# A change to a kernel

A Trainium2 kernel in raw Bass. Each change is traced through the code before it is run; then its result is given, and at the end why.

## The inputs

From the reference program:

~~~python
kernel_name = 'mk_early_fusion_d4_tok_img1024_r4_2449fb'
~~~

The reference program's inputs, by name, type and shape:

~~~text
x: float32 [4, 3, 96, 96]
txt: float32 [4, 512, 256]
L0_tok_W: float32 [256, 768]
L0_tok_b: float32 [256]
L0_tok_cls_token: float32 [1, 1, 256]
L0_tok_pos_embedding: float32 [1, 37, 256]
L0_attn_W_qkv: float32 [3072, 256]
L0_attn_W_out: float32 [256, 512]
L0_ffn_weight: float32 [256, 256]
L0_ffn_bias: float32 [256]
L1_attn_w_qkv: float32 [256, 768]
L1_attn_b_qkv: float32 [768]
L1_attn_w_out: float32 [256, 256]
L1_attn_b_out: float32 [256]
L1_ffn_w_gate: float32 [1024, 256]
L1_ffn_w_up: float32 [1024, 256]
L1_ffn_w_down: float32 [256, 1024]
L2_attn_Wq: float32 [256, 256]
L2_attn_bq: float32 [256]
L2_attn_Wk: float32 [256, 256]
L2_attn_bk: float32 [256]
L2_attn_Wv: float32 [256, 256]
L2_attn_bv: float32 [256]
L2_attn_Wo: float32 [256, 256]
L2_attn_bo: float32 [256]
L2_ffn_w_gate: float32 [704, 256]
L2_ffn_w_up: float32 [704, 256]
L2_ffn_w_down: float32 [256, 704]
L3_attn_log_A_real: float32 [64]
L3_attn_log_A_imag: float32 [64]
L3_attn_B_w: float32 [128, 256]
L3_attn_C_w: float32 [256, 128]
L3_attn_D_w: float32 [256, 256]
L3_ffn_shared_up: float32 [1024, 256]
L3_ffn_shared_gate: float32 [1024, 256]
L3_ffn_shared_down: float32 [256, 1024]
L3_ffn_routed_up: float32 [7, 1024, 256]
L3_ffn_routed_gate: float32 [7, 1024, 256]
L3_ffn_routed_down: float32 [7, 256, 1024]
L3_ffn_router_w: float32 [7, 256]
~~~

## The kernel

This version passes the check below. Parts that the changes do not touch are left out, as marked.

~~~python
from contextlib import ExitStack
import concourse.bass as bass
from concourse import mybir
F32 = mybir.dt.float32
BF16 = mybir.dt.bfloat16
I32 = mybir.dt.int32
ALU = mybir.AluOpType
ACT = mybir.ActivationFunctionType
AX = mybir.AxisListType
B = 4
D = 256
KD = D // 128
# ... lines 13 to 15 left out
TP = 110
NJ = 5
SP = TP * NJ
NT = B * NJ
# ... lines 20 to 28 left out
        sb = lambda name, shape, dt=F32: ctx.enter_context(nc.sbuf_tensor(name, shape, dt))
# ... lines 30 to 42 left out
def stage_tokens(k):
# ... lines 44 to 46 left out
    with ExitStack() as ctx:
        sb = lambda name, shape, dt=F32: ctx.enter_context(nc.sbuf_tensor(name, shape, dt))
        sem = lambda name: k.semaphore(name)
# ... lines 50 to 54 left out
        ps = ctx.enter_context(nc.psum_tensor("tok_ps", [NP, B, BANK], F32))
# ... lines 56 to 101 left out
def emit_layernorm(k, dve, base, ln, b, tiles, ready=None):
    nc = k.nc
    n = 0
    def link(ins):
        nonlocal n
        n += 1
        ins.then_inc(ln.chain, 1)
        dve.wait_ge(ln.chain, base * LN_LINKS + n)
    for j in range(tiles):
        last = nc.vector.bn_stats(ln.stats[:, j], k.h[0:TP, b * tiles + j])
    link(last)
    me, se, mo, so = (ln.stats[:, :, i] for i in (1, 2, 4, 5))
    diff, mean, dev, var, rstd, half = (ln.small[:, i, 0:tiles] for i in range(6))
    nc.vector.tensor_tensor(diff, me, mo, ALU.subtract)
# ... lines 116 to 126 left out
    for j in range(tiles if ready is not None else 0):
        nc.vector.tensor_scalar(ln.xn[:, j], k.h[0:TP, b * tiles + j], mean[:, j:j + 1], rstd[:, j:j + 1],
                                ALU.subtract, ALU.mult).then_inc(ready, 1)
# ... lines 130 to 132 left out
class LayerNorm:
    def __init__(self, sb, sem, tiles, kept=None):
        self.stats = sb("ln_stats", [TP, tiles, 6])
        self.small = sb("ln_small", [TP, 6, tiles])
        self.xn = sb("ln_xn", [TP, kept or tiles, D])
        self.chain = sem("ln_chain")
def stage_attention0(k):
# ... lines 140 to 146 left out
    with ExitStack() as ctx:
        sb = lambda name, shape, dt=F32: ctx.enter_context(nc.sbuf_tensor("a0_" + name, shape, dt))
        sem = lambda name: k.semaphore("a0_" + name)
# ... lines 150 to 154 left out
        ln = LayerNorm(sb, sem, NJ)
# ... lines 156 to 175 left out
        ps = ctx.enter_context(nc.psum_tensor("a0_ps", [128, 8, BANK], F32))
# ... lines 177 to 189 left out
        pv_mm, o_norm, ct_ps, ct_done, out_mm, h_done = (
            sem(n) for n in ("pv_mm", "o_norm", "ct_ps", "ct_done", "out_mm", "h_done"))
# ... lines 192 to 247 left out
        def _(act):
# ... lines 249 to 254 left out
            with act.Fori(0, B) as b:
# ... lines 256 to 316 left out
                for j in range(NJ):
                    act.wait_ge(ct_ps, b * NJ + j + 1)
                    act.wait_ge(out_mm, b * NJ + j + 1)
# ... lines 320 to 338 left out
        def _(dve):
# ... lines 340 to 342 left out
            dve.sem_inc(h_done, 2)
            for w in range(NW):
                dve.wait_ge(w_hi, w + 1)
                nc.vector.scalar_tensor_tensor(wlo[:, :, w * INNER:(w + 1) * INNER], wstage[:],
                                               SCALE if w in (3, 4) else 1.0,
                                               whi[:, :, w * INNER:(w + 1) * INNER], ALU.mult, ALU.subtract
                                               ).then_inc(w_lo, 1)
            with dve.Fori(0, B) as b:
                emit_layernorm(k, dve, b, ln, b, NJ, xn_ready)
                dve.wait_ge(x_hi, b + 1)
                nc.vector.tensor_tensor(xlo[:, :, 0:4 * TP], ps[:, 0:4:2, 0:4 * TP], xhi[:, :, 0:4 * TP], ALU.subtract)
                nc.vector.tensor_tensor(xlo[:, :, 4 * TP:SP], ps[:, 1:4:2, 0:TP], xhi[:, :, 4 * TP:SP], ALU.subtract
                                        ).then_inc(x_lo, 1)
                with dve.Fori(0, NW) as w:
                    for u in range(4):
                        dve.wait_ge(proj_hi, (b * NW + w) * 4 + u + 1 + CREDIT)
                        q = 4 + u % 2 * 2
                        nc.vector.tensor_tensor(stg[:, u, 1].rearrange("p (a c) -> p a c", a=2),
                                                ps[:, q:q + 2, 0:HALF],
                                                stg[:, u, 0].rearrange("p (a c) -> p a c", a=2), ALU.subtract
# ... lines 363 to 368 left out
                def second(head, u, hp, step):
# ... lines 370 to 392 left out
                    if 0 <= step - 3 < NJ:
# ... lines 394 to 397 left out
                        nc.vector.tensor_scalar(ctxo[:, i, bass.ds(head * DH, DH)],
# ... lines 399 to 401 left out
                for j in range(NJ):
                    dve.wait_ge(out_mm, b * NJ + j + 1 + 2)
                    nc.vector.tensor_tensor(k.h[0:TP, b * NJ + j], k.h[0:TP, b * NJ + j], ps[0:TP, 2 + j % 2, 0:D],
                                            ALU.add).then_inc(h_done, 1)
        @block.tensor
        def _(pe):
            pe.sem_inc(tr_mm, 2)
            pe.sem_inc(pv_mm, 2)
            pe.sem_inc(out_mm, 2)
            pe.wait_ge(w_lo, NW)
            pe.wait_ge(wout_in, 32)
            with pe.Fori(0, B) as b:
                for j in range(NJ):
                    pe.wait_ge(xn_ready, b * NJ + j + 1)
                    for c in range(2):
                        q, col = (2 * c, j * TP) if j < 4 else (2 * c + 1, 0)
                        ins = nc.tensor.transpose(ps[:, q, col:col + TP], ln.xn[:, j, c * 128:(c + 1) * 128],
                                                  k.ident[0:TP, 0:TP])
                    ins.then_inc(xT_ps, 1)
                with pe.Fori(0, NW) as w:
                    pe.wait_ge(x_lo, b + 1)
                    for u in range(4):
# ... lines 424 to 426 left out
                        for c in range(2):
                            wh = whi[:, c, bass.ds(w * INNER + u * 128, 128)]
                            wl = wlo[:, c, bass.ds(w * INNER + u * 128, 128)]
# ... lines 430 to 445 left out
                def first(head, u, hp, j):
                    n = b * HEADS + head
                    ku, vu, qu, qc = mixed[u][:, 0], mixed[u][:, 1], double[u][:, 0], double[u][:, 1]
                    if j == 0:
                        pe.wait_ge(landed[u], (b * HP + hp + 1) * 96)
                        if isinstance(head, int) and head == 0:
# ... lines 452 to 476 left out
                def second(head, u, hp, step):
# ... lines 478 to 521 left out
                    if 0 <= step - 3 < NJ:
# ... lines 523 to 525 left out
                        for j in range(i + 1):
                            ins = nc.tensor.matmul(ps[0:TP, 7, 0:DH],
                                                   pT[:, i % 2, j], v[:, j, bass.ds(head * DH, DH)],
# ... lines 529 to 532 left out
                for j in range(NJ + 1):
# ... lines 534 to 540 left out
                    if j >= 1:
                        i = j - 1
                        pe.wait_ge(ct_done, b * NJ + i + 1)
                        pe.wait_ge(h_done, b * NJ + i + 1)
# ... lines 545 to 547 left out
                        ins.then_inc(out_mm, 1)
ROUND = 1.5 * 2.0 ** 23
def stage_ffn0(k):
# ... lines 551 to 553 left out
    with ExitStack() as ctx:
        sb = lambda n, shape, dt=F32: ctx.enter_context(nc.sbuf_tensor("f0_" + n, shape, dt))
        sem = lambda n: k.semaphore("f0_" + n)
        ln = LayerNorm(sb, sem, NT)
# ... lines 558 to 577 left out
        ps = ctx.enter_context(nc.psum_tensor("f0_ps", [128, 4, BANK], F32))
        w_in, w_abs, w_mean, link, x_max, x_all, scales = (
            sem(n) for n in ("w_in", "w_abs", "w_mean", "link", "x_max", "x_all", "scales"))
        shifted, quantised, transposed, xq_done, out_mm, scaled, h_done = (
            sem(n) for n in ("shifted", "quantised", "transposed", "xq_done", "out_mm", "scaled", "h_done"))
# ... lines 583 to 588 left out
        def _(pool):
            pool.wait_ge(w_abs, 1)
            nc.gpsimd.partition_all_reduce(wall[:], wsum[:], 128, bass.bass_isa.ReduceOp.add).then_inc(w_mean, 1)
            for i in range(2):
                pool.wait_ge(x_max, i + 1)
                nc.gpsimd.partition_all_reduce(xall[:, i:i + 1], xmax[:, i:i + 1], TP, bass.bass_isa.ReduceOp.max
                                               ).then_inc(x_all, 1)
        @block.vector
        def _(dve):
# ... lines 598 to 607 left out
            emit_layernorm(k, dve, 0, ln, 0, NT)
            TS, TT, STT = nc.vector.tensor_scalar, nc.vector.tensor_tensor, nc.vector.scalar_tensor_tensor
            mean, var, rstd = (ln.small[:, i] for i in (1, 3, 4))
            (dmax, sa, sb_, ah, al, bh, bl, pa, ra, p1, e1, p2, e2, res, pm, lowm, eq, g0, pg, eg, rg, pc, ec,
             scale) = (fine[:, i] for i in range(24))
            for j in range(NT):
                last = TS(ln.xn[:, j], k.h[0:TP, j], mean[:, j:j + 1], None, ALU.subtract)
            chained(last)
            chained(nc.vector.tensor_reduce(dmax, ln.xn[:], AX.X, ALU.max, apply_absolute_value=True))
            def split(a, t, high, low):
                chained(STT(t, a, 4097.0, a, ALU.mult, ALU.subtract))
                chained(STT(high, a, 4097.0, t, ALU.mult, ALU.subtract))
                chained(TT(low, a, high, ALU.subtract))
            def product(a, b, p, e):
# ... lines 622 to 625 left out
                chained(TT(ra, pa, p, ALU.subtract))
# ... lines 627 to 632 left out
            chained(TT(res, res, e2, ALU.subtract))
            chained(TT(e1, e1, var, ALU.mult))
            chained(TT(res, res, e1, ALU.subtract))
# ... lines 636 to 651 left out
            chained(nc.vector.scalar_tensor_tensor(wq[:], w[:], thr[:, 0:1], wneg[:], ALU.is_gt, ALU.subtract))
# ... lines 653 to 661 left out
            chained(TT(pg, pg, eg, ALU.subtract))
            chained(TS(eg, g0, xall[:, 1:2], None, ALU.mult))
            chained(TT(pg, pg, eg, ALU.subtract))
# ... lines 665 to 670 left out
            for g in range(NG + 1):
                if g < NG:
                    u = g % 2
                    for tile in range(GROUP):
                        j = g * GROUP + tile
                        ins = TS(t[:, u, tile * D:(tile + 1) * D], ln.xn[:, j], inv[:, j:j + 1], ROUND,
# ... lines 677 to 681 left out
                    nc.vector.tensor_scalar(q[:, u].rearrange("p t c -> p (t c)"), t[:, u], ROUND, None, ALU.subtract
                                            ).then_inc(quantised, 1)
                if g >= 1:
                    i = g - 1
                    u = i % 2
                    dve.wait_ge(out_mm, i + 1)
# ... lines 688 to 698 left out
                    ins.then_inc(h_done, 1)
        @block.scalar
        def _(act):
            for g in range(NG):
                act.wait_ge(transposed, g + 1)
                if g >= 2:
                    act.wait_ge(out_mm, g - 1)
# ... lines 706 to 708 left out
        def _(pe):
            for g in range(NG + 1):
                if g < NG:
                    pe.wait_ge(quantised, g + 1)
# ... lines 713 to 720 left out
                if g >= 1:
# ... lines 722 to 730 left out
                    ins.then_inc(out_mm, 1)
# ... lines 732 to 758 left out
def ahead(head, n):
    return not isinstance(head, int) or 0 <= head + n < 16
def stage_attention16(k, name, rope, causal):
# ... lines 762 to 768 left out
    with ExitStack() as ctx:
        sb = lambda n, shape, dt=F32: ctx.enter_context(nc.sbuf_tensor(f"{name}_{n}", shape, dt))
        sem = lambda n: k.semaphore(f"{name}_{n}")
        ln = LayerNorm(sb, sem, NT, NJ)
# ... lines 773 to 798 left out
        ps = ctx.enter_context(nc.psum_tensor(name + "_ps", [128, 8, BANK], F32))
# ... lines 800 to 810 left out
        v_set, ctx_in, ctx_norm, out_mm, h_done = (
            sem(n) for n in ("v_set", "ctx_in", "ctx_norm", "out_mm", "h_done"))
# ... lines 813 to 849 left out
        def _(pool):
# ... lines 851 to 855 left out
            with pool.Fori(0, B) as b:
                for m in range(4 + 1):
                    if m < 4:
                        pool.wait_ge(high, b * 4 + m + 1)
                        nc.gpsimd.tensor_tensor(rest[:, m % 2], feat[:, m % 2], stg[:, m % 2, 0], ALU.subtract
                                                ).then_inc(rested, 1)
                    if m >= 1:
                        i = m - 1
                        pool.wait_ge(middle, b * 4 + i + 1)
                        nc.gpsimd.tensor_tensor(stg[:, i % 2, 2], rest[:, i % 2], stg[:, i % 2, 1], ALU.subtract
                                                ).then_inc(low, 1)
        @block.scalar
        def _(act):
# ... lines 869 to 886 left out
            def batch(b):
                def rows(head):
                    act.wait_ge(m_mm, b * HEADS + head + 1)
                    slot = bass.ds(head, 1)
# ... lines 891 to 893 left out
                def step(head, u, pair):
# ... lines 895 to 905 left out
                    if isinstance(head, int) and head == HH:
                        restack(0)
                def take(pair):
                    n = b * HEADS + pair * 2
                    act.wait_ge(pv_mm, n + 2 + 2)
                    nc.scalar.copy(pairs[:, bass.ds(pair, 1)].rearrange("p o (a c) -> p (o a) c", a=2),
# ... lines 912 to 924 left out
        def _(dve):
            dve.sem_inc(h_done, 2)
# ... lines 927 to 935 left out
            emit_layernorm(k, dve, 0, ln, 0, NT)
            mean, rstd = ln.small[:, 1], ln.small[:, 4]
            with dve.Fori(0, B) as b:
                for j in range(NJ):
                    t = b * NJ + j
                    nc.vector.tensor_scalar(ln.xn[:, j], k.h[0:TP, t], mean[:, bass.ds(t, 1)], rstd[:, bass.ds(t, 1)],
                                            ALU.subtract, ALU.mult).then_inc(xn_ready, 1)
# ... lines 943 to 962 left out
            def batch(b):
# ... lines 964 to 970 left out
                def split(head, u):
# ... lines 972 to 975 left out
                    nc.vector.tensor_tensor(nr[:, u], nm[:, u], m3[:, u, :, 0], ALU.subtract).then_inc(m_link, 1)
# ... lines 977 to 979 left out
                    nc.vector.tensor_tensor(m3[:, u, :, 2], nr[:, u], m3[:, u, :, 1], ALU.subtract).then_inc(m_split, 1)
                def place(head, u):
                    dve.wait_ge(pv_mm, b * HEADS + head + 1)
                    nc.vector.tensor_scalar(vh[:, u, :, u], v[:, bass.ds(b * NJ, NJ), bass.ds(head * DH, DH)],
# ... lines 984 to 996 left out
                def step(head, u, pair):
# ... lines 998 to 1003 left out
                    if isinstance(head, int) and head == HH + 1:
                        normalise(0)
                def out():
                    normalise(1)
                    for j in range(NJ):
                        dve.wait_ge(out_mm, b * NJ + j + 1 + 2)
                        nc.vector.tensor_tensor(k.h[0:TP, b * NJ + j], k.h[0:TP, b * NJ + j],
                                                ps[0:TP, 2 + j % 2, 0:D], ALU.add).then_inc(h_done, 1)
# ... lines 1012 to 1014 left out
        def _(pe):
            pe.sem_inc(out_mm, 2)
# ... lines 1017 to 1019 left out
            with pe.Fori(0, B) as b:
                for j in range(NJ):
                    pe.wait_ge(xn_ready, b * NJ + j + 1)
                    for c in range(2):
                        q, col = (2 * c, j * TP) if j < 4 else (2 * c + 1, 0)
                        ins = nc.tensor.transpose(ps[:, q, col:col + TP], ln.xn[:, j, c * 128:(c + 1) * 128],
# ... lines 1026 to 1047 left out
            def batch(b):
# ... lines 1049 to 1063 left out
                def part(stack, head, rows, c0, width):
                    return stack[0:rows, bass.ds(head, 1), c0:c0 + width].rearrange("p o c -> p (o c)")
# ... lines 1066 to 1089 left out
                def values(head, u, j):
# ... lines 1091 to 1097 left out
                    for a in range(2):
                        c0, c1 = max(a * HALF, kstart(j)), (a + 1) * HALF
                        if c0 < c1:
                            last = j == NJ - 1 or kstart(j + 1) >= c1
                            ins = nc.tensor.matmul(ps[0:64, 6 + a, c0 - a * HALF:HALF],
                                                   vh[0:rows, u, j].rearrange("p a f -> p (a f)"),
                                                   pT[0:rows, u, j, c0:c1], start=(u == 0 and j == 0),
                                                   stop=(u == 1 and last), skip_group_check=True)
                    if j == NJ - 1:
                        ins.then_inc(pv_mm, 1)
                def start():
                    for i in range(NJ):
                        scores(0, i, 0 if i == 0 else None)
                    for i in range(NJ):
                        scores(1, i)
                    maxima(0, 0)
                def step(head, u, pair):
                    if isinstance(head, int) and head == 0:
                        pe.wait_ge(h_done, b * NJ + 2)
                    for i in range(NJ):
                        if ahead(head, 2):
                            scores(head + 2, i, 1 if isinstance(head, int) and head + 2 == HH and i == 0 else None)
                        key_major(head, u, i)
                        if ahead(head, -1):
                            values(head - 1, 1 - u, i)
                        if i == 1 and ahead(head, 1):
                            maxima(head + 1, 1 - u)
                    if isinstance(head, int) and head in (HH - 1, HEADS - 1):
                        pe.wait_ge(st_mm, (b * HEADS + head + 1) * NJ)
                        pe.sem_inc(used[head // HH], 1)
                def finish():
                    for i in range(NJ):
                        values(HEADS - 1, 1, i)
                def out():
                    pe.wait_ge(ctx_norm, (b + 1) * 2)
                    for j in range(NJ):
                        pe.wait_ge(h_done, b * NJ + j + 1)
                        to = ps[0:TP, 2 + j % 2, 0:D]
                        for c in range(2):
                            nc.tensor.matmul(to, ctxT[:, c, j * TP:(j + 1) * TP], wout[:, c], start=(c == 0),
                                             stop=False)
                        nc.tensor.matmul(to, ones1[:], bout[:], start=False, stop=True).then_inc(out_mm, 1)
                return start, step, finish, out
            over_batches(pe, batch)
def stage_attention1(k):
    stage_attention16(k, "a1", True, False)
def stage_attention2(k):
    stage_attention16(k, "a2", False, True)
def pipeline(eng, n, step):
    assert n % 2 == 0
    step(0, 0, True, False)
    with eng.Fori(0, (n - 2) // 2) as i:
        step(i * 2 + 1, 1, True, True)
        step(i * 2 + 2, 0, True, True)
    step(n - 1, 1, True, True)
    step(n, 0, False, True)
def stage_ffn1(k):
    nc = k.nc
    F = 1024
    KF = F // 128
    with ExitStack() as ctx:
        sb = lambda n, shape, dt=F32: ctx.enter_context(nc.sbuf_tensor("f1_" + n, shape, dt))
        sem = lambda n: k.semaphore("f1_" + n)
        ln = LayerNorm(sb, sem, NT)
        w = sb("w", [128, 3, 2 * F])
        wneg = sb("wneg", [128, 2 * F])
        wq = sb("wq", [128, 3, 2 * F], BF16)
        wpart = sb("wpart", [128, 3, 2 * F // 32])
        wsum = sb("wsum", [128, 3])
        wall = sb("wall", [128, 3])
        wmean = sb("wmean", [128, 3])
        wscale = sb("wscale", [128, 3])
        rmax = sb("rmax", [TP, NT])
        sx = sb("sx", [TP, NT])
# ... lines 1172 to 1178 stand in the diff
        gated = sb("gated", [TP, F])
        raw = sb("raw", [TP, 2, F])
        hq1 = sb("hq1", [TP, F])
        hq = sb("hq", [TP, 2, F], BF16)
        hT = sb("hT", [128, 2, KF, TP], BF16)
        sm = sb("sm", [TP, 2, 6])
        od = sb("od", [TP, 2])
        ps = ctx.enter_context(nc.psum_tensor("f1_ps", [128, 4, BANK], F32))
        psT = ctx.enter_context(nc.psum_tensor("f1_psT", [128, 2, 2 * BANK], BF16))
        pso = ctx.enter_context(nc.psum_tensor("f1_pso", [128, 2, BANK], F32))
        w_in = [sem(f"w_in{i}") for i in range(3)]
        w_abs, w_mean, link, xn_ready, w_done, scales = (
            sem(n) for n in ("w_abs", "w_mean", "link", "xn_ready", "w_done", "scales"))
        shifted, quantised, q_tr, xq_done, gu_mm, tanhed, products, chain, hq_done, h_tr, hT_done, out_mm, h_done = (
            sem(n) for n in ("shifted", "quantised", "q_tr", "xq_done", "gu_mm", "tanhed", "products", "chain",
                             "hq_done", "h_tr", "hT_done", "out_mm", "h_done"))
        block = ctx.enter_context(nc.Block())
        CHAIN = 9
        gate_w = wq[:, 0].rearrange("p (c n) -> p c n", c=2)
        up_w = wq[:, 1].rearrange("p (c n) -> p c n", c=2)
        down_w = wq[:, 2].rearrange("p (c n) -> p c n", c=KF)
        @block.sync
        def _(sp):
            for i, n in enumerate(("gate", "up", "down")):
                sp.dma_start(w[:, i].rearrange("p (c n) -> p c n", c=KF if i == 2 else 2),
                             k.ins["f1_" + n].rearrange("(c p) n -> p c n", p=128)).then_inc(w_in[i], 16)
        @block.gpsimd
        def _(pool):
            pool.wait_ge(w_abs, 3)
            nc.gpsimd.partition_all_reduce(wall[:], wsum[:], 128, bass.bass_isa.ReduceOp.add).then_inc(w_mean, 1)
        @block.vector
        def _(dve):
            links = 0
            def chained(ins):
                nonlocal links
                links += 1
                ins.then_inc(link, 1)
                dve.wait_ge(link, links)
            for i in range(3):
                dve.wait_ge(w_in[i], 16)
                chained(nc.vector.tensor_reduce(wpart[:, i], w[:, i].rearrange("p (a b) -> p a b", b=32), AX.X, ALU.add,
                                                apply_absolute_value=True))
                nc.vector.tensor_reduce(wsum[:, i:i + 1], wpart[:, i], AX.X, ALU.add).then_inc(w_abs, 1)
            emit_layernorm(k, dve, 0, ln, 0, NT, xn_ready)
            dve.wait_ge(xn_ready, NT)
            chained(nc.vector.tensor_reduce(rmax[:], ln.xn[:], AX.X, ALU.max, apply_absolute_value=True))
            chained(nc.vector.tensor_scalar(rmax[:], rmax[:], 1e-5, None, ALU.max))
            chained(nc.vector.reciprocal(sx[:], rmax[:]))
            nc.vector.tensor_scalar(sx[:], sx[:], 127.0, None, ALU.mult)
            dve.wait_ge(w_mean, 1)
            chained(nc.vector.tensor_scalar(wmean[:], wall[:], 1.0 / (D * F), 1e-5, ALU.mult, ALU.max))
            chained(nc.vector.reciprocal(wscale[:], wmean[:]))
            for i in range(3):
                chained(nc.vector.tensor_scalar(w[:, i], w[:, i], wscale[:, i:i + 1], None, ALU.mult))
                chained(nc.vector.tensor_scalar(wneg[:], w[:, i], -0.5, None, ALU.is_lt))
                chained(nc.vector.scalar_tensor_tensor(wq[:, i], w[:, i], 0.5, wneg[:], ALU.is_gt, ALU.subtract))
            chained(nc.vector.tensor_scalar(ag[:], rmax[:], wmean[0:TP, 0:1], 1.0 / 127.0, ALU.mult, ALU.mult))
            nc.vector.tensor_scalar(agh[:], ag[:], 0.5, None, ALU.mult)
            chained(nc.vector.tensor_scalar(cgu[:], rmax[:], wmean[0:TP, 1:2], 0.5 / 127.0, ALU.mult, ALU.mult))
            chained(nc.vector.tensor_tensor(cgu[:], cgu[:], ag[:], ALU.mult))
            dve.sem_inc(w_done, 1)
# ... lines 1240 to 1249 stand in the diff
                    n = 0
                    def link_tile(ins):
                        nonlocal n
# ... lines 1253 to 1258 stand in the diff
                                                             ps[0:TP, 0:2], ALU.add, ALU.mult))
                    nc.vector.tensor_tensor(raw[:, u].rearrange("p (a c) -> p a c", a=2),
                                            gated[:].rearrange("p (a c) -> p a c", a=2), ps[0:TP, 2:4], ALU.mult
                                            ).then_inc(products, 1)
                    dve.wait_ge(products, t + 1)
# ... lines 1264 to 1271 stand in the diff
                    link_tile(nc.vector.tensor_scalar(sm[:, u, 4:5], sm[:, u, 3:4], 127.0, c, ALU.mult, ALU.mult))
                    link_tile(nc.vector.tensor_scalar(od[:, u:u + 1], sm[:, u, 2:3], wmean[0:TP, 2:3], 1.0 / 127.0,
                                                      ALU.mult, ALU.mult))
                    link_tile(nc.vector.tensor_scalar(hq1[:], raw[:, u], sm[:, u, 4:5], ROUND, ALU.mult, ALU.add))
                    link_tile(nc.vector.tensor_scalar(hq[:, u], hq1[:], ROUND, None, ALU.subtract))
                    dve.sem_inc(hq_done, 1)
                    assert n == CHAIN
                if back:
                    i = t - 1
                    dve.wait_ge(out_mm, i + 1)
                    nc.vector.scalar_tensor_tensor(k.h[0:TP, i], pso[0:TP, 1 - u, 0:D], od[:, 1 - u:2 - u],
                                                   k.h[0:TP, i], ALU.mult, ALU.add).then_inc(h_done, 1)
            pipeline(dve, NT, step)
        @block.scalar
        def _(act):
            nc.scalar.preload_act_table(ACT.Exp)
            act.wait_ge(w_done, 1)
            def copy_x(t, u):
                act.wait_ge(q_tr, t + 1)
                nc.scalar.copy(xq[:, u].rearrange("p c i -> p (c i)"), psT[:, 0, 0:2 * TP]).then_inc(xq_done, 1)
            copy_x(0, 0)
            def step(t, u, front, back):
                if front:
                    act.wait_ge(gu_mm, t + 1)
                    nc.scalar.activation(th[:].rearrange("p (a c) -> p a c", a=2), ps[0:TP, 0:2], ACT.Tanh,
                                         scale=agh[:, bass.ds(t, 1)]).then_inc(tanhed, 1)
                    if not (isinstance(t, int) and t == NT - 1):
                        copy_x(t + 1, 1 - u)
                if back:
                    i = t - 1
                    act.wait_ge(h_tr, i + 1)
                    nc.scalar.copy(hT[:, 1 - u].rearrange("p c i -> p (c i)"), psT[:, 1, 0:KF * TP]
                                   ).then_inc(hT_done, 1)
            pipeline(act, NT, step)
        @block.tensor
        def _(pe):
            pe.wait_ge(w_done, 1)
            def turn_x(t, u):
                pe.wait_ge(quantised, t + 1)
                for c in range(2):
                    ins = nc.tensor.transpose(psT[:, 0, c * TP:(c + 1) * TP], q[:, u, c * 128:(c + 1) * 128],
                                              k.identb[0:TP, 0:TP])
                ins.then_inc(q_tr, 1)
            turn_x(0, 0)
            def step(t, u, front, back):
                if front:
                    pe.wait_ge(xq_done, t + 1)
                    if not (isinstance(t, int) and t == 0):
                        pe.wait_ge(products, t)
                    for i, wt in enumerate((gate_w, up_w)):
                        for a in range(2):
                            for c in range(2):
                                ins = nc.tensor.matmul(ps[0:TP, 2 * i + a], xq[:, u, c],
                                                       wt[:, c, a * 512:(a + 1) * 512], start=(c == 0), stop=(c == 1))
                    ins.then_inc(gu_mm, 1)
                    if not (isinstance(t, int) and t == NT - 1):
                        turn_x(t + 1, 1 - u)
                if back:
                    i = t - 1
                    v = 1 - u
                    pe.wait_ge(hq_done, i + 1)
                    pe.wait_ge(hT_done, i + 1)
                    for c in range(KF):
                        ins = nc.tensor.transpose(psT[:, 1, c * TP:(c + 1) * TP], hq[:, v, c * 128:(c + 1) * 128],
                                                  k.identb[0:TP, 0:TP])
                    ins.then_inc(h_tr, 1)
                    pe.wait_ge(hT_done, i + 2)
                    pe.wait_ge(h_done, i + 1)
                    for c in range(KF):
                        ins = nc.tensor.matmul(pso[0:TP, v, 0:D], hT[:, v, c], down_w[:, c], start=(c == 0),
                                               stop=(c == KF - 1))
                    ins.then_inc(out_mm, 1)
# ... lines 1344 to 1365 left out
def stage_ffn2(k):
    nc = k.nc
    F = 704
    KF = 6
# ... lines 1370 to 1373 left out
    with ExitStack() as ctx:
        sb = lambda n, shape, dt=F32: ctx.enter_context(nc.sbuf_tensor("f2_" + n, shape, dt))
        sem = lambda n: k.semaphore("f2_" + n)
        ln = LayerNorm(sb, sem, NT)
# ... lines 1378 to 1395 left out
        hh = sb("hh", [128, 2, KF, TP], BF16)
        hl = sb("hl", [128, 2, KF, TP], BF16)
        ps = ctx.enter_context(nc.psum_tensor("f2_ps", [128, 8, BANK], F32))
# ... lines 1399 to 1402 left out
        products, h_quant, h_tr, h_hi, h_lo, out_mm, h_done = (
            sem(n) for n in ("products", "h_quant", "h_tr", "h_hi", "h_lo", "out_mm", "h_done"))
# ... lines 1405 to 1433 left out
        def _(act):
# ... lines 1435 to 1443 left out
            def step(t, u, front, back):
                if front:
                    act.wait_ge(gu_mm, t + 1)
                    nc.scalar.activation(th[:].rearrange("p (a c) -> p a c", a=2), ps[0:TP, 0:2, 0:FH], ACT.Tanh,
                                         scale=0.5).then_inc(tanhed, 1)
                    if not (isinstance(t, int) and t == NT - 1):
                        copy_x(t + 1, 1 - u)
                if back:
                    i, v = t - 1, 1 - u
                    act.wait_ge(h_tr, i + 1)
                    nc.scalar.copy(hh[:, v, 0:4].rearrange("p c i -> p (c i)"), ps[:, 5, 0:4 * TP])
                    nc.scalar.copy(hh[:, v, 4], ps[:, 6, 0:TP])
                    nc.scalar.copy(hh[0:64, v, 5], ps[0:64, 6, TP:2 * TP]).then_inc(h_hi, 1)
            pipeline(act, NT, step)
        @block.vector
        def _(dve):
            wl = 0
            def w_link(ins):
                nonlocal wl
                wl += 1
                ins.then_inc(w_chain, 1)
                dve.wait_ge(w_chain, wl)
            def w_low(f):
                dve.wait_ge(w_hi, f + 1)
                for hi, lo, r, at in FILLS[f][2]:
                    nc.vector.tensor_tensor(lo, ps[0:r, f % 2, at], hi, ALU.subtract).then_inc(w_lo, 1)
            done = 0
            for n in range(LOADS):
                dve.wait_ge(w_in[n % 2], 16 * (n // 2 + 1))
                cols, rows = (HC, WR) if n < 4 else (2 * F, 128)
                x = (wbuf[0:rows, n % 2, 0:cols]).rearrange("p (b s) -> p b s", s=16)
                emit_fp4(k, w_link, x, x, wax[0:rows, 0:cols].rearrange("p (b s) -> p b s", s=16),
                         wc[0:rows, 0:cols].rearrange("p (b s) -> p b s", s=16), wsm, rows)
                dve.sem_inc(w_quant, 1)
                while done < len(FILLS) and FILLS[done][0] < n:
                    w_low(done)
                    done += 1
            emit_layernorm(k, dve, 0, ln, 0, NT, xn_ready)
            while done < len(FILLS):
                w_low(done)
                done += 1
            dve.wait_ge(xn_ready, NT)
            dve.sem_inc(h_done, 1)
            blocks = lambda t: t.rearrange("p (b s) -> p b s", s=16)
            def quant(base, x, out, w, between=None):
                n = 0
                def link(ins):
                    nonlocal n
                    n += 1
                    ins.then_inc(chain, 1)
                    dve.wait_ge(chain, base + n)
                    if n == 6 and between is not None:
                        between()
                emit_fp4(k, link, blocks(x), blocks(out), blocks(ax[:, 0:w]), blocks(cnt[:, 0:w]), sm, TP)
                assert n == FP4_LINKS, n
            def quant_x(t, u):
                quant((t * 2 - 1) * FP4_LINKS if not isinstance(t, int) or t else 0, ln.xn[:, t], xq[:, u], D)
                dve.sem_inc(x_quant, 1)
            def x_low(t, u):
                dve.wait_ge(x_hi, t + 1)
                nc.vector.tensor_tensor(xl[:, u].rearrange("p c i -> p (c i)"), ps[:, 4, 0:2 * TP],
                                        xh[:, u].rearrange("p c i -> p (c i)"), ALU.subtract).then_inc(x_lo, 1)
            quant_x(0, 0)
            x_low(0, 0)
            def step(t, u, front, back):
                if front:
                    last = isinstance(t, int) and t == NT - 1
                    two = lambda s: s.rearrange("p (a c) -> p a c", a=2)
                    dve.wait_ge(tanhed, t + 1)
                    nc.vector.scalar_tensor_tensor(two(gated[:]), two(th[:]), 1.0, ps[0:TP, 0:2, 0:FH],
                                                   ALU.add, ALU.mult).then_inc(products, 1)
                    dve.wait_ge(products, t * 2 + 1)
                    nc.vector.scalar_tensor_tensor(two(hm[:]), two(gated[:]), 0.5, ps[0:TP, 2:4, 0:FH],
                                                   ALU.mult, ALU.mult).then_inc(products, 1)
                    if not last:
# ... lines 1519 to 1536 stand in the diff
            for f, (n, parts, dests) in enumerate(FILLS):
                pe.wait_ge(w_quant, n + 1)
                if f >= 2:
                    pe.wait_ge(w_lo, f - 1)
                for t, c, r, cols in parts:
                    ins = nc.tensor.transpose(ps[0:cols, f % 2, t * r:(t + 1) * r],
                                              wview(n)[:, t, c * 128:c * 128 + cols], k.ident[0:r, 0:r])
                ins.then_inc(w_tr, 1)
            pe.wait_ge(w_lo, len(FILLS))
            def turn_x(t, u):
                pe.wait_ge(x_quant, t + 1)
                for c in range(2):
                    ins = nc.tensor.transpose(ps[:, 4, c * TP:(c + 1) * TP], xq[:, u, c * 128:(c + 1) * 128],
                                              k.ident[0:TP, 0:TP])
                ins.then_inc(x_tr, 1)
            turn_x(0, 0)
            def step(t, u, front, back):
                if front:
                    pe.wait_ge(x_lo, t + 1)
                    if not (isinstance(t, int) and t == 0):
                        pe.wait_ge(products, t * 2)
                    for i in range(2):
                        for a in range(2):
                            at = slice(a * FH, (a + 1) * FH)
                            for c in range(2):
                                for n, (x, w) in enumerate(((xh, guh), (xh, gul), (xl, guh))):
                                    ins = nc.tensor.matmul(ps[0:TP, 2 * i + a, 0:FH], x[:, u, c], w[:, c, i, at],
                                                           start=(c == 0 and n == 0), stop=(c == 1 and n == 2))
                    ins.then_inc(gu_mm, 1)
                    if not (isinstance(t, int) and t == NT - 1):
                        turn_x(t + 1, 1 - u)
                if back:
                    i, v = t - 1, 1 - u
                    pe.wait_ge(h_quant, i + 1)
                    for c in range(KF):
                        r = rows_of(c)
                        ins = nc.tensor.transpose(ps[0:r, 5 + c // 4, c % 4 * TP:(c % 4 + 1) * TP],
                                                  hq[:, v, c * 128:c * 128 + r], k.ident[0:TP, 0:TP])
                    ins.then_inc(h_tr, 1)
                    pe.wait_ge(h_lo, i + 1)
                    pe.wait_ge(h_done, i + 1)
                    for c in range(KF):
                        r = rows_of(c)
                        for n, (x, w) in enumerate(((hh, dh), (hh, dl), (hl, dh))):
                            ins = nc.tensor.matmul(ps[0:TP, 7, 0:D], x[0:r, v, c], w[0:r, c],
                                                   start=(c == 0 and n == 0), stop=(c == KF - 1 and n == 2))
                    ins.then_inc(out_mm, 1)
            pipeline(pe, NT, step)
def stage_ffn3(k):
    nc = k.nc
    E = 8
    R = 7
    F = 1024
    KF = F // 128
    TC = 4
    CH = TC * TP
    NC = NT // TC
    BE = NC * KF
    LAG = 2
    SLOTS = 4
    NW = 3
    with ExitStack() as ctx:
        sb = lambda n, shape, dt=F32: ctx.enter_context(nc.sbuf_tensor("f3_" + n, shape, dt))
        sem = lambda n: k.semaphore("f3_" + n)
        ln = LayerNorm(sb, sem, NT, 2)
        router = sb("router", [128, KD, R])
        xf = sb("xf", [128, 2, KD, TP])
        xhi = sb("xhi", [128, KD, NTOK], BF16)
        xlo = sb("xlo", [128, KD, NTOK], BF16)
        logit = sb("logit", [TP, NT, R])
        prob = sb("prob", [TP, NT, R])
        first = sb("first", [TP, NT, R])
# ... lines 1609 to 1621 left out
        ps = ctx.enter_context(nc.psum_tensor("f3_ps", [128, 8, BANK], F32))
# ... lines 1623 to 1626 left out
        gu_mm, tanhed, chain, products, alo_done, down_mm, h_done = (
            sem(n) for n in ("gu_mm", "tanhed", "chain", "products", "alo_done", "down_mm", "h_done"))
        block = ctx.enter_context(nc.Block())
        def experts(eng, step, last):
            with eng.Fori(0, E // 2) as pair:
# ... lines 1632 to 1635 left out
                last(pair)
# ... lines 1637 to 1646 left out
        def _(dve):
# ... lines 1648 to 1653 left out
            emit_layernorm(k, dve, 0, ln, 0, NT)
            dve.sem_inc(products, 2)
            dve.sem_inc(h_done, 1)
            dve.sem_inc(xlo_done, 2)
            mean, rstd = ln.small[:, 1], ln.small[:, 4]
            def normalise(t, u):
                nc.vector.tensor_scalar(ln.xn[:, u], k.h[0:TP, t], mean[:, bass.ds(t, 1)], rstd[:, bass.ds(t, 1)],
                                        ALU.subtract, ALU.mult).then_inc(xn_ready, 1)
            normalise(0, 0)
            def rest(t, u, front, back):
                if front:
                    if not (isinstance(t, int) and t == NT - 1):
                        normalise(t + 1, 1 - u)
                    dve.wait_ge(x_copied, t + 1 + 2)
                    cols = bass.ds(t * TP, TP)
                    nc.vector.tensor_tensor(xlo[:, :, cols], xf[:, u], xhi[:, :, cols], ALU.subtract
# ... lines 1670 to 1678 left out
            TT(logit[:], logit[:], over(best), ALU.subtract).then_inc(expd, 1)
# ... lines 1680 to 1699 left out
            def add_out(e, c):
                dve.wait_ge(down_mm, (e * NC + c + 1) * KF + SLOTS)
                for j in range(TC):
                    t = c * TC + j
                    ins = STT(k.h[0:TP, t], ps[0:TP, DOWN + j, 0:D],
                              share[:].rearrange("p e t -> p (e t)")[:, bass.ds(e * NT + t, 1)],
                              k.h[0:TP, t], ALU.mult, ALU.add)
                ins.then_inc(h_done, 1)
            def step(e, p, c, start):
                for f in range(KF):
# ... lines 1710 to 1718 left out
                    if f == LAG and not start:
                        if isinstance(c, int):
# ... lines 1721 to 1725 left out
        def _(act):
# ... lines 1727 to 1729 left out
            def split_hi(e, p, i):
                if i == 0:
                    act.wait_ge(w_in, (e + 1) * 16)
                if i == 2 and not isinstance(e, int):
                    act.wait_ge(down_mm, (e - 1) * BE + SLOTS)
                nc.scalar.copy(whi[:, p, i], wst[:, i]).then_inc(w_hi, 1)
            def turn(t, u, front, back):
                if front:
# ... lines 1738 to 1742 left out
                    nc.scalar.copy(xhi[:, :, bass.ds(t * TP, TP)], src).then_inc(x_copied, 1)
                if back:
# ... lines 1745 to 1751 left out
            def step(e, p, c, start):
                for f in range(KF):
                    act.wait_ge(gu_mm, (e * NC + c) * KF + f + 1)
                    nc.scalar.activation(th[:, f % 2], ps[:, f % 2, 0:CH], ACT.Tanh, scale=0.5).then_inc(tanhed, 1)
                    if isinstance(c, int) and f in (2, 4, 6):
# ... lines 1757 to 1759 left out
        def _(pool):
            pool.sem_inc(alo_done, 2)
            def split_lo(e, p, i):
                pool.wait_ge(w_hi, e * NW + i + 1)
                nc.gpsimd.tensor_tensor(wlo[:, p, i], wst[:, i], whi[:, p, i], ALU.subtract).then_inc(w_lo, 1)
            for i in range(NW):
                split_lo(0, 0, i)
            def step(e, p, c, start):
                for f in range(KF):
                    n = (e * NC + c) * KF + f
                    pool.wait_ge(products, n + 1 + 2)
                    nc.gpsimd.tensor_tensor(alo[:, f % SLOTS], act32[:, f % 2], ahi[:, f % SLOTS], ALU.subtract
                                            ).then_inc(alo_done, 1)
                    if isinstance(c, int) and f in (3, 5, 7):
# ... lines 1774 to 1776 left out
        def _(pe):
# ... lines 1778 to 1780 left out
            def turn(t, u, front, back):
                if front:
                    pe.wait_ge(xn_ready, t + 1)
                    pe.wait_ge(x_copied, t + 1)
                    for c in range(KD):
                        ins = nc.tensor.transpose(ps[:, u, c * TP:(c + 1) * TP], ln.xn[:, u, c * 128:(c + 1) * 128],
                                                  k.ident[0:TP, 0:TP])
                    ins.then_inc(x_tr, 1)
                if back:
# ... lines 1790 to 1798 left out
            def down(n, p, f, head=None):
                if head is not None:
                    pe.wait_ge(h_done, head + 1)
# ... lines 1802 to 1810 left out
            def step(e, p, c, start):
                base = (e * NC + c) * KF
                if isinstance(c, int):
                    pe.wait_ge(w_lo, (e + 1) * NW)
                for f in range(KF):
                    pe.wait_ge(products, base + f + 1)
                    for i in range(2):
                        n = 0
                        for x, ww in ((xhi, whi), (xhi, wlo), (xlo, whi)):
                            for q in range(KD):
                                col = q * F + f * 128
                                ins = nc.tensor.matmul(ps[:, 2 * i + f % 2, 0:CH], ww[:, p, i, col:col + 128],
                                                       x[:, q, bass.ds(c * CH, CH)], start=(n == 0), stop=(n == 5))
# ... lines 1824 to 1827 left out
                    elif not start:
                        down(base + f - LAG, p if not isinstance(c, int) else 1 - p, f - LAG + KF)
            def last(pair):
                for f in range(LAG):
                    down((pair * 2 + 2) * BE - LAG + f, 1, KF - LAG + f)
            experts(pe, step, last)
def stage_attention3(k):
# ... lines 1835 to 1838 left out
    with ExitStack() as ctx:
        sb = lambda n, shape, dt=F32: ctx.enter_context(nc.sbuf_tensor("s3_" + n, shape, dt))
        sem = lambda n: k.semaphore("s3_" + n)
        ln = LayerNorm(sb, sem, NT)
# ... lines 1843 to 1860 left out
        w_in, xn_ready, link, logs, x_tr, xT_done, bu_mm, chain, states, y_mm, h_done = (
            sem(n) for n in ("w_in", "xn_ready", "link", "logs", "x_tr", "xT_done", "bu_mm", "chain", "states",
                             "y_mm", "h_done"))
# ... lines 1864 to 1873 left out
        def _(dve):
# ... lines 1875 to 1880 left out
            emit_layernorm(k, dve, 0, ln, 0, NT, xn_ready)
# ... lines 1882 to 1884 left out
            TS, TT, STT = nc.vector.tensor_scalar, nc.vector.tensor_tensor, nc.vector.scalar_tensor_tensor
# ... lines 1886 to 1916 left out
            for i, n in enumerate(STEPS):
                src_re, src_im = (turn_re, turn_im) if i == 0 else (tr, ti)
                if i:
# ... lines 1920 to 1922 left out
                    chained(TT(tr, a1, a2, ALU.subtract))
# ... lines 1924 to 1932 left out
                STT(cos[:, n:n + m], cos[:, 0:m], tr, t1[:, 0:m], ALU.mult, ALU.subtract)
                chained(STT(sin[:, n:n + m], sin[:, 0:m], tr, t2[:, 0:m], ALU.mult, ALU.add))
            dve.sem_inc(h_done, 2)
            halves = lambda a: a.rearrange("p (a c) -> p a c", a=2)
            def step(b, u, front, back):
                if front:
# ... lines 1939 to 1952 left out
                if back:
                    for j in range(NJ):
                        t = (b - 1) * NJ + j
                        dve.wait_ge(y_mm, t + 1)
                        nc.vector.tensor_tensor(k.h[0:TP, t], psy[0:TP, j % 2, 0:D], k.h[0:TP, t], ALU.add
                                                ).then_inc(h_done, 1)
            pipeline(dve, B, step)
        @block.scalar
        def _(act):
# ... lines 1962 to 1964 left out
            def step(b, u, front, back):
                if front:
                    if not (isinstance(b, int) and b < 2):
# ... lines 1968 to 1976 left out
        def _(pe):
            pe.wait_ge(w_in, 3 * 16)
            def step(b, u, front, back):
                if front:
                    pe.wait_ge(xn_ready, NT)
                    for i, js in enumerate(GROUPS):
                        if not (isinstance(b, int) and b == 0 and i < 2):
                            pe.wait_ge(xT_done, b * GN + i - (0, 2, 1)[i])
                        for c in range(KD):
                            for j in js:
                                col = (c * len(js) + j - js[0]) * TP
                                ins = nc.tensor.transpose(psx[:, i % 2, col:col + TP],
                                                          ln.xn[:, b * NJ + j, c * 128:(c + 1) * 128],
# ... lines 1990 to 1992 left out
                    if not (isinstance(b, int) and b == 0):
# ... lines 1994 to 2001 left out
                if back:
                    v = 1 - u
                    pe.wait_ge(states, b)
                    for j in range(NJ):
                        pe.wait_ge(h_done, (b - 1) * NJ + j + (2 if j == 0 else 1))
# ... lines 2007 to 2110 left out
~~~

## The check

Each version is built for the chip and then run in the instruction-level simulator with its race detector on. The run must end, and the outputs must be finite and agree with the reference within bounds. A version can fail by a data race, a semaphore race, a deadlock, NaN or inf, wrong values, a read of memory that it has not written, or a refusal by the build. The simulator fills memory that was never written with NaN and refuses most reads of bytes that still belong to an earlier tile.

## Change 1, to the kernel above

~~~diff
--- before.py
+++ after.py
@@ -1172,7 +1172,7 @@
         ag = sb("ag", [TP, NT])
         agh = sb("agh", [TP, NT])
         cgu = sb("cgu", [TP, NT])
-        q1 = sb("q1", [TP, D])
+        q1 = sb("q1", [TP, 2, D])
         q = sb("q", [TP, 2, D], BF16)
         xq = sb("xq", [128, 2, 2, TP], BF16)
         th = sb("th", [TP, F])
@@ -1240,10 +1240,10 @@
             dve.sem_inc(h_done, 2)
             dve.sem_inc(hT_done, 1)
             def quantise(t, u):
-                nc.vector.tensor_scalar(q1[:], ln.xn[:, t], sx[:, bass.ds(t, 1)], ROUND, ALU.mult, ALU.add
+                nc.vector.tensor_scalar(q1[:, u], ln.xn[:, t], sx[:, bass.ds(t, 1)], ROUND, ALU.mult, ALU.add
                                         ).then_inc(shifted, 1)
                 dve.wait_ge(shifted, t + 1)
-                nc.vector.tensor_scalar(q[:, u], q1[:], ROUND, None, ALU.subtract).then_inc(quantised, 1)
+                nc.vector.tensor_scalar(q[:, u], q1[:, u], ROUND, None, ALU.subtract).then_inc(quantised, 1)
             quantise(0, 0)
             def step(t, u, front, back):
                 if front:
@@ -1253,6 +1253,8 @@
                         n += 1
                         ins.then_inc(chain, 1)
                         dve.wait_ge(chain, t * CHAIN + n)
+                    if not (isinstance(t, int) and t == NT - 1):
+                        quantise(t + 1, 1 - u)
                     dve.wait_ge(tanhed, t + 1)
                     link_tile(nc.vector.scalar_tensor_tensor(gated[:].rearrange("p (a c) -> p a c", a=2),
                                                              th[:].rearrange("p (a c) -> p a c", a=2), 1.0,
@@ -1264,8 +1266,6 @@
                     c = cgu[:, bass.ds(t, 1)]
                     link_tile(nc.vector.tensor_reduce(sm[:, u, 0:1], raw[:, u], AX.X, ALU.max,
                                                       apply_absolute_value=True))
-                    if not (isinstance(t, int) and t == NT - 1):
-                        quantise(t + 1, 1 - u)
                     link_tile(nc.vector.tensor_tensor(sm[:, u, 1:2], sm[:, u, 0:1], c, ALU.mult))
                     link_tile(nc.vector.tensor_scalar(sm[:, u, 2:3], sm[:, u, 1:2], 1e-5, None, ALU.max))
                     link_tile(nc.vector.reciprocal(sm[:, u, 3:4], sm[:, u, 2:3]))
@@ -1519,18 +1519,26 @@
                         quant_x(t + 1, 1 - u)
                     dve.wait_ge(products, t * 2 + 2)
                     quant((t * 2 + (1 if last else 2)) * FP4_LINKS, hm[:], hq[:, u], F,
-                          None if last else lambda: x_low(t + 1, 1 - u))
+                          lambda: lows(t, u, back, last))
                     dve.sem_inc(h_quant, 1)
                 if back:
-                    i, v = t - 1, 1 - u
-                    dve.wait_ge(h_hi, i + 1)
-                    nc.vector.tensor_tensor(hl[:, v, 0:4].rearrange("p c i -> p (c i)"), ps[:, 5, 0:4 * TP],
-                                            hh[:, v, 0:4].rearrange("p c i -> p (c i)"), ALU.subtract)
-                    nc.vector.tensor_tensor(hl[:, v, 4], ps[:, 6, 0:TP], hh[:, v, 4], ALU.subtract)
-                    nc.vector.tensor_tensor(hl[0:64, v, 5], ps[0:64, 6, TP:2 * TP], hh[0:64, v, 5], ALU.subtract
-                                            ).then_inc(h_lo, 1)
-                    dve.wait_ge(out_mm, i + 1)
-                    nc.vector.tensor_tensor(k.h[0:TP, i], k.h[0:TP, i], ps[0:TP, 7, 0:D], ALU.add).then_inc(h_done, 1)
+                    if not front:
+                        h_low(t - 1, 1 - u)
+                    dve.wait_ge(out_mm, t)
+                    nc.vector.tensor_tensor(k.h[0:TP, t - 1], k.h[0:TP, t - 1], ps[0:TP, 7, 0:D], ALU.add
+                                            ).then_inc(h_done, 1)
+            def lows(t, u, back, last):
+                if back:
+                    h_low(t - 1, 1 - u)
+                if not last:
+                    x_low(t + 1, 1 - u)
+            def h_low(i, v):
+                dve.wait_ge(h_hi, i + 1)
+                nc.vector.tensor_tensor(hl[:, v, 0:4].rearrange("p c i -> p (c i)"), ps[:, 5, 0:4 * TP],
+                                        hh[:, v, 0:4].rearrange("p c i -> p (c i)"), ALU.subtract)
+                nc.vector.tensor_tensor(hl[:, v, 4], ps[:, 6, 0:TP], hh[:, v, 4], ALU.subtract)
+                nc.vector.tensor_tensor(hl[0:64, v, 5], ps[0:64, 6, TP:2 * TP], hh[0:64, v, 5], ALU.subtract
+                                        ).then_inc(h_lo, 1)
             pipeline(dve, NT, step)
         @block.tensor
         def _(pe):
~~~

### Trace

1. Hunks in order.
   - `q1` grows from `[TP, D]` to `[TP, 2, D]` F32.
   - `quantise` writes and reads `q1[:, u]`; semaphores `shifted` and `quantised` are unchanged.
   - In ffn1's `step`, `quantise(t + 1, 1 - u)` now comes before `dve.wait_ge(tanhed, t + 1)`. It touches `q1`, `q`, `shifted` and `quantised`.
   - It is removed from its place after the `sm[:, u, 0:1]` reduce.
   - In ffn2's `step`, the callback given to `quant` becomes `lows(t, u, back, last)`, also on the last tile.
   - The `back` part keeps only the add from bank 7. The three `hl` subtractions (banks 5 and 6, waiting `h_hi`, incrementing `h_lo`) move to `h_low`, which is called in the callback, or directly when `front` is false.

2. Space and shape. `q1` adds 1,024 bytes per partition. The tensors printed in `stage_ffn1` come to about 100 KB, and `k.h` adds 20 tiles of 1,024 bytes against about 208 KiB. `q1[:, u]` is `[110, 256]`, matching `ln.xn[:, t]` and `q[:, u]`. All are SBUF operands starting at partition 0, so the Vector operands share a quadrant.

3. ffn1: is `q[:, 1 - u]` still being read by PE when the earlier quantise overwrites it? The old reader is `turn_x(t - 1, 1 - u)`, which raises `q_tr` to t.
   - ACT runs `copy_x(t - 1)` after `act.wait_ge(q_tr, t)` and raises `xq_done` to t.
   - PE waits `xq_done` at t before the gate/up matmuls of tile t-1, then raises `gu_mm` to t.
   - ACT's tanh of tile t-1 follows and raises `tanhed` to t.
   - DVE waited for `tanhed` >= t during step t-1.

   With t=2, `quantise(3, 1)` overwrites tile 1's slot, and step 1 waited `tanhed` >= 2. With t=0, `quantise(1, 1)` writes slot 1 for the first time. At t=18 tile 19 is written, and t=19 is excluded. The wait in the previous step closes this, so the removed cover of `tanhed` >= t+1 is not needed.

4. ffn1: `q1` reuse on the same engine. `quantise(0, 0)` ends with a read of `q1[:, 0]` that nothing waits for. Now `quantise(1, 1)` follows at once, but it writes `q1[:, 1]`, which is disjoint. `quantise(2, 0)` writes slot 0 in step 1, after step 0 waited on later DVE completions: `shifted` >= 2 and all nine `chain` links. The Trainium skill calls the Vector queue strict FIFO, so the read is behind those. Inside one call, `dve.wait_ge(shifted, t + 1)` orders write before read.

5. ffn1: counts and progress. `shifted` and `quantised` have DVE as sole incrementer, with one increment per tile in order; tile 1 waits `shifted` >= 2. `CHAIN` still counts nine because quantise never used `link_tile`. The moved call waits only on its own instruction, so it cannot block `tanhed`. Could PE transpose tile t+1 into `psT[:, 0]` too early, since `quantised` now arrives sooner? PE first waits `xq_done` >= t+1, the completed ACT read of tile t, and only then runs `turn_x(t + 1)`. `copy_x(t + 1)` still follows `gu_mm` >= t+1, so `xq` slots hold. No opening here.

6. ffn1: neighbours at the removed place. The reduce into `sm[:, u, 0:1]` is a `link_tile`, and its reader follows its `chain` wait. `sx` and `ln.xn` are complete before the first quantise through `xn_ready` and the later chained operations. None of these neighbours depended on the quantise sitting there.

7. ffn2: does waiting for `h_hi` inside quantisation form a cycle? Take middle step t=5.
   - DVE has `tanhed` >= 6, emits `products`, and `quant_x(6)` raises `x_quant` to 7. Then `quant(hm)` reaches link 6 and waits `h_hi` >= 5.
   - PE in step 5 has issued the gate/up matmuls. `turn_x(6)` needs `x_quant` >= 7, which is met. It then needs `h_quant` >= 5, raised at the end of DVE step 4, and transposes into banks 5 and 6, raising `h_tr` to 5.
   - ACT runs `copy_x(6)`, then sees `h_tr` >= 5, copies and raises `h_hi` to 5.
   - DVE runs `h_low(4, ...)`, raising `h_lo` to 5, then `x_low(6)`, whose `x_hi` comes from the already issued `copy_x(6)`.
   - PE needs `h_done` >= 5: initial 1 plus four adds from steps 1 to 4. It raises `out_mm` to 5; DVE's `wait_ge(out_mm, t)` is 5.

   No cycle: `h_hi` for tile 4 does not need the `h_quant` of tile 5.

8. ffn2: ends of the pipeline. At t=0 `back` is false, so `lows` only does `x_low(1, 1)`. At t=19 `last` is true: PE and ACT skip their x parts, `lows` does `h_low(18, 0)`, and `h_hi` >= 19 comes from tile 18. Step 20 has `front` false and calls `h_low(19, 1)`, then waits `out_mm` >= 20. Each tile gets exactly one `h_low`. The callback runs once per `quant`, at `n == 6`. Non-last tiles already depended on that point, and `h_low` adds no chain link, so `assert n == FP4_LINKS` is unaffected. `lows` and `h_low` are defined before `pipeline(dve, NT, step)` calls them.

9. ffn2: buffer reuse with the new order.
   - `hl[:, v]` at step t was last read by tile t-3's matmuls; DVE waited `out_mm` >= t-2 in step t-2.
   - `hq[:, u]` at step t was last read by tile t-2's transposes; `h_low(t - 2)` in step t-1 waited `h_hi` >= t-1, which follows `h_tr`. That wait is now in the middle of step t-1's quantisation, still before step t's writes.
   - `h_low` uses `hl`, `hh` and `ps`, none of them the visible quant scratch `ax`, `cnt`, `sm`, `hm`.
   - `xl` slot 1-u was last read by tile t-1's gate/up matmuls, and `tanhed` already covers those.

10. ffn2: PSUM banks. While DVE reads banks 5 and 6, ACT has finished them by `h_hi`, and PE is held by `pe.wait_ge(h_lo, i + 1)`. Afterwards PE writes bank 7 while DVE reads bank 4 in `x_low`: different banks. Bank 7 is read after `out_mm` and rewritten only after `h_done`. Bank 4 is rewritten by `turn_x(t + 2)` after the `x_lo` >= t+2 wait opening PE step t+1. The Trainium skill asks for guards by bank × quadrant, and these waits give them.

11. Weighing. No fault was found. The riskiest new access is the early write of `q[:, 1 - u]`, closed by the previous step's `dve.wait_ge(tanhed, t + 1)`. Next is the early `h_hi` wait, closed by PE's `h_quant` wait naming the previous tile. The forecast is a pass.

Verdict before the run: it passes the check (chance of passing: 94 in 100).

### Result

The version passed the check.

## Why change 1 passed

A near version failed with a data race:

~~~text
RaceCondition: Single-core race (core 0)
WRITE(f1_q1) without proper synchronization with prior op READ(f1_q1) which is DVE instruction #2363, but this WRITE is only synchronized with DVE instructions through #2362.
Prior Instruction I-8235 : DVE TensorScalarPtr wait:S[f1_shifted]>=1 out=[dt.bfloat16@f1_q_set:[[512, 110], [1, 256]]] in=[dt.float32@f1_q1_set:[[256, 110], [1, 256]], 12582912] op0=AluOpType.subtract reverse0=False op1=AluOpType.bypass reverse1=False apply_transpose=False is_tensor_scalar_addr=False is_scalar_tensor_tensor=False is_tensor_tensor_scan=False negate_second_output=False  update:S[f1_quantised]++1
[cut]
~~~

From that version to this one:

~~~diff
--- before.py
+++ after.py
@@ -1173,5 +1173,5 @@
         agh = sb("agh", [TP, NT])
         cgu = sb("cgu", [TP, NT])
-        q1 = sb("q1", [TP, D])
+        q1 = sb("q1", [TP, 2, D])
         q = sb("q", [TP, 2, D], BF16)
         xq = sb("xq", [128, 2, 2, TP], BF16)
@@ -1241,8 +1241,8 @@
             dve.sem_inc(hT_done, 1)
             def quantise(t, u):
-                nc.vector.tensor_scalar(q1[:], ln.xn[:, t], sx[:, bass.ds(t, 1)], ROUND, ALU.mult, ALU.add
+                nc.vector.tensor_scalar(q1[:, u], ln.xn[:, t], sx[:, bass.ds(t, 1)], ROUND, ALU.mult, ALU.add
                                         ).then_inc(shifted, 1)
                 dve.wait_ge(shifted, t + 1)
-                nc.vector.tensor_scalar(q[:, u], q1[:], ROUND, None, ALU.subtract).then_inc(quantised, 1)
+                nc.vector.tensor_scalar(q[:, u], q1[:, u], ROUND, None, ALU.subtract).then_inc(quantised, 1)
             quantise(0, 0)
             def step(t, u, front, back):
~~~

The place most easily broken is the write of `q1` in `quantise(1, 1)`, now issued before `dve.wait_ge(tanhed, t + 1)` in step 0. `quantise(0, 0)` ends with a read of `q1` that increments `quantised`, and DVE waits for nothing between that read and this write.

The near version had one `q1[:]`. Its message names the prior READ, with `wait:S[f1_shifted]>=1` and `update:S[f1_quantised]++1`: the subtract of tile 0, DVE instruction #2363. The later WRITE is "only synchronized with DVE instructions through #2362". The unprinted writer is likely the first `tensor_scalar` of `quantise(1, 1)`.

`q1 = sb("q1", [TP, 2, D])` with `q1[:, u]` puts that write in slot 1 while the read is in slot 0. Slot 0 is next written by `quantise(2, 0)` in step 1. By then DVE has waited `shifted` >= 2 and nine `chain` links, all on instructions behind the read.

The passing kernel before the change kept one buffer safely because `quantise(t + 1, 1 - u)` stood behind the `tanhed` wait, two `link_tile` waits and the `products` wait.

The deciding rule comes from the message: a Vector write needs a wait or an explicit drain that covers the earlier read, even on one engine. Whether this write-after-read would go wrong on a chip is not run.

The trace in hindsight. The forecast was right. Step 4 decided it: it names the unwaited read `q1[:, 0]`, the disjoint slot 1, and the `shifted` and nine `chain` completions before slot 0 returns. The nine recounts: gated, the maximum, five more small ones up to `od`, `hq1` and `hq`. The `h_done` sum of step 7, 1 plus 4, recounts to 5. One phrase of step 4 is too wide: PE's `turn_x(0, 0)` does wait for that read through `quantised`; it is DVE that has no wait for it before `quantise(1, 1)`. 

Step 11 ranked the early write of `q[:, 1 - u]` as the riskiest access; the near run puts the fault at `q1`. Step 9 touches quantisation scratch and step 8 the callback's place, while the body of `emit_fp4` is left out; the pass settles both for the simulator. Step 9 does not treat `hh`, whose reuse ACT's `h_tr` wait orders: PE raises `h_tr` behind its `h_lo` wait and its matmuls of the earlier tile in that slot.

To carry over. When a write to a single scratch tile is moved ahead of same-engine waits, find which of those waits covered the last read of that tile. If none remains, check that the new slot differs and that a later waited completion comes before the slot returns.
